# A change to a kernel

A Trainium2 kernel in raw Bass. Each change is traced through the code before it is run; then its result is given, and at the end why.

## The inputs

The reference program's inputs, by name, type and shape:

~~~text
x: float32 [64, 128, 128]
ctx_1024: float32 [64, 77, 128]
mask_Bx1xSxS2_ik1: int32 [64, 1, 128, 77]
L0_xattn_w_out: float32 [128, 128]
L0_xattn_b_out: float32 [128]
L0_ffn_router_w: float32 [16, 128]
L0_ffn_correction_bias: float32 [16]
L0_ffn_gate_w: float32 [16, 128, 32]
L0_ffn_up_w: float32 [16, 128, 32]
L0_ffn_down_w: float32 [16, 32, 128]
L0_ffn_shared_gate_w: float32 [256, 128]
L0_ffn_shared_up_w: float32 [256, 128]
L0_ffn_shared_down_w: float32 [128, 256]
L1_xattn_ln_m_g: float32 [128]
L1_xattn_ln_m_b: float32 [128]
L1_xattn_ln_l_g: float32 [128]
L1_xattn_ln_l_b: float32 [128]
L1_xattn_Wq: float32 [128, 1024]
L1_xattn_Wkv: float32 [128, 2048]
L1_xattn_Wout: float32 [1024, 128]
L1_ffn_w_gate: float32 [384, 128]
L1_ffn_w_up: float32 [384, 128]
L1_ffn_w_down: float32 [128, 384]
~~~

## The kernel

This version passes the check below. Parts that the changes do not touch are left out, as marked.

~~~python
from contextlib import ExitStack
import numpy as np
import concourse.bass as bass
from concourse import mybir
F32 = mybir.dt.float32
F32R = mybir.dt.float32r
BF16 = mybir.dt.bfloat16
I32 = mybir.dt.int32
I16 = mybir.dt.int16
U16 = mybir.dt.uint16
ALU = mybir.AluOpType
ACT = mybir.ActivationFunctionType
AX = mybir.AxisListType
RMAX = bass.bass_isa.ReduceOp.max
P = 128
EPS = 1e-5
MASKED = -(2.0 ** 73)
ROUND = 1.5 * 2.0 ** 23
# ... lines 19 to 71 left out
def staggered(eng, n, stages):
# ... lines 73 to 79 left out
    if n > 12:
        with eng.Fori(1, n // 6 - 1) as i:
# ... lines 82 to 85 left out
class Core:
    def __init__(self, nc, stack, clear=False):
        self.nc, self.stack = nc, stack
        self.sems = [] if clear else None
        if clear:
            stack.callback(self.clear)
    def clear(self):
        self.nc.clear_and_free_semaphores(self.sems)
        self.nc.all_engine_barrier()
    def sb(self, name, shape, dt):
        return self.stack.enter_context(self.nc.sbuf_tensor(name, shape, dt))
    def sem(self, name):
        if self.sems is not None:
# ... lines 99 to 165 stand in the diff
        n = jobs[0][1].shape[1]
        mean_gap = core.sb(name + "_mean_gap", [P, n], F32)
        var = core.sb(name + "_var", [P, n], F32)
        root = core.sb(name + "_root", [P, n], F32)
        first = core.sb(name + "_first", [P, n], F32)
        step = core.sem(name + "_vector_step")
        var_ready = core.sem(name + "_var_ready")
        rooted = core.sem(name + "_rooted")
        block = stack.enter_context(nc.Block())
        @block.vector
        def _(dve):
            steps, roots = 0, 0
            def then(instruction):
                nonlocal steps
                instruction.then_inc(step, 1)
                steps += 1
                dve.wait_ge(step, steps)
            for stats, mean, rstd, p, twice in jobs:
                gap, v, r, f, m = mean_gap[0:p, :], var[0:p, :], root[0:p, :], first[0:p, :], mean[0:p, :, 0]
                then(nc.vector.tensor_tensor(gap, stats[0:p, :, 1], stats[0:p, :, 4], ALU.subtract))
                then(nc.vector.tensor_tensor(gap, gap, gap, ALU.mult))
                then(nc.vector.tensor_tensor(m, stats[0:p, :, 1], stats[0:p, :, 4], ALU.add))
                then(nc.vector.tensor_scalar(m, m, 0.5, None, ALU.mult))
                then(nc.vector.tensor_tensor(v, stats[0:p, :, 2], stats[0:p, :, 5], ALU.add))
                then(nc.vector.tensor_scalar(gap, gap, 0.25, EPS, ALU.mult, ALU.add))
                then(nc.vector.scalar_tensor_tensor(v, v, 1.0 / P, gap, ALU.mult, ALU.add))
                nc.vector.tensor_scalar(v, v, 0.0, None, ALU.add).then_inc(var_ready, 1)
                roots += 1
                dve.wait_ge(rooted, roots)
                if not twice:
                    then(nc.vector.reciprocal(rstd[0:p, :, 0], r))
                    continue
                then(nc.vector.reciprocal(f, r))
                then(nc.vector.tensor_scalar(v, v, -EPS, None, ALU.add))
                then(nc.vector.tensor_tensor(v, v, f, ALU.mult))
                then(nc.vector.tensor_tensor(v, v, f, ALU.mult))
                nc.vector.tensor_scalar(v, v, EPS, None, ALU.add).then_inc(var_ready, 1)
                roots += 1
                dve.wait_ge(rooted, roots)
                then(nc.vector.reciprocal(r, r))
                then(nc.vector.tensor_tensor(rstd[0:p, :, 0], r, f, ALU.mult))
        @block.scalar
        def _(act):
            roots = 0
            for stats, mean, rstd, p, twice in jobs:
                for _ in range(1 + twice):
# ... lines 212 to 218 stand in the diff
    D = 128
    SCALE = float(1.0 / np.sqrt(np.float32(D)))
    with ExitStack() as stack:
        core = Core(nc, stack, clear=True)
        ctx = core.sb("a0_ctx", [S, 4, D], F32)
        mask = core.sb("a0_mask", [P, 4, S], I32)
        maskb = core.sb("a0_mask_bias", [P, 4, S], BF16)
        xn = core.sb("a0_xn", [P, D], F32)
        q_hi = core.sb("a0_q_hi", [P, 2, P], F32R)
# ... lines 228 to 230 left out
        kb_hi = core.sb("a0_k_by_head_hi", [P, 2, W], F32R)
        kb_lo = core.sb("a0_k_by_head_lo", [P, 2, W], F32R)
# ... lines 233 to 243 left out
        zeroed = core.sem("a0_zeroed")
# ... lines 245 to 247 left out
        turned = core.sem("a0_turned")
# ... lines 249 to 261 left out
        kept = core.sem("a0_turned_probs_kept")
# ... lines 263 to 267 left out
        TURN, PT, AV, SCORES = bank[0], bank[1:3], bank[3], bank[4:8]
        Y = AV[:, 128:256]
        block = stack.enter_context(nc.Block())
        @block.sync
        def _(sp):
            def load(b, k, first):
                if not first:
                    wait(sp, v_ready, b - 3)
                    wait(sp, ctx_stat_done, b - 3)
                    wait(sp, turned, b - 3)
                sp.dma_start(ctx[:, k, :], dram["ctx"][b]).then_inc(ctx_in[k], 16)
            def load_masks(i):
                sp.dma_start(mask[:, :, :], dram["mask"][bass.ds(4 * i, 4)].rearrange("b q s -> q b s")).then_inc(mask_in, 16)
# ... lines 281 to 291 stand in the diff
            nc.gpsimd.memset(ones[:, :, :, :], 1.0).then_inc(zeroed, 1)
            nc.gpsimd.memset(heads[:, :, :], 0.0).then_inc(zeroed, 1)
            pool.wait_ge(zeroed, 3)
            nc.gpsimd.tensor_tensor(heads[:, :, :], heads[:, :, :], T["headmask"][:, :].unsqueeze(2).to_broadcast([P, 4, S]), ALU.add).then_inc(zeroed, 1)
            pool.wait_ge(zeroed, 4)
            def by_head(t, p):
                wait(pool, masked, 4 * (t - 1))
                pool.wait_ge(k_hi_ready, t + 1)
                nc.gpsimd.tensor_tensor(kb_hi[:, p, :].rearrange("p (i s) -> p i s", i=4), k_hi[:, :].bitcast(F32).unsqueeze(1).to_broadcast([P, 4, S]),
                                        heads[:, :, :], ALU.mult).then_inc(kb_ready, 1)
                pool.wait_ge(k_lo_ready, t + 1)
                nc.gpsimd.tensor_tensor(kb_lo[:, p, :].rearrange("p (i s) -> p i s", i=4), k_lo[:, :].bitcast(F32).unsqueeze(1).to_broadcast([P, 4, S]),
# ... lines 304 to 311 left out
            def scale(n, half, p):
                pool.wait_ge(rden_done, 2 * n + half + 1)
                h = slice(8 * half, 8 * half + 8)
                nc.gpsimd.tensor_tensor(probs[:, p, h, :], probs[:, p, h, :], rden[:, h].unsqueeze(2).to_broadcast([P, 8, S]), ALU.mult).then_inc(scaled, 1)
# ... lines 316 to 328 left out
        def _(dve):
            dve.wait_ge(zeroed, 4)
            def normal_rows(t):
                wait(dve, turned, t)
                nc.vector.tensor_scalar(xn[:, :], T["x"][:, t, :], T["mean"][:, t, :], T["rstd"][:, t, :], ALU.subtract, ALU.mult).then_inc(xn_ready, 1)
# ... lines 334 to 340 left out
            def low_keys(t):
# ... lines 342 to 344 left out
                nc.vector.tensor_tensor(k_lo[:, :], TURN[:, P:P + S], k_hi[:, :].bitcast(F32), ALU.subtract).then_inc(k_lo_ready, 1)
            def low_queries(t, p):
                dve.wait_ge(q_hi_ready, t + 1)
                wait(dve, masked, 4 * (t - 1))
                nc.vector.tensor_tensor(q_lo[:, p, :], TURN[:, 0:P], q_hi[:, p, :].bitcast(F32), ALU.subtract).then_inc(q_lo_ready, 1)
            def keep_max(n, g):
                dve.wait_ge(masked, 4 * n + g + 1)
                nc.vector.tensor_reduce(negmax[:, 4 * g:4 * g + 4], SCORES[g][:, 0:W].rearrange("p (i s) -> p i s", i=4),
                                        AX.X, ALU.max, negate=True).then_inc(max_done, 1)
            def invert(n, half, p):
                h = slice(8 * half, 8 * half + 8)
                dve.wait_ge(exp_done, 4 * n + 2 * half + 2)
                nc.vector.tensor_reduce(den[:, h], probs[:, p, h, :], AX.X, ALU.add).then_inc(den_done, 1)
                dve.wait_ge(den_done, 2 * n + half + 1)
                nc.vector.reciprocal(rden[:, h], den[:, h]).then_inc(rden_done, 1)
            def add(b):
                dve.wait_ge(y_done, b + 1)
                nc.vector.tensor_tensor(T["x"][:, b, :], Y, T["x"][:, b, :], ALU.add).then_inc(x_ready, 1)
            def statistics(b):
                dve.wait_ge(x_ready, b + 1)
                nc.vector.bn_stats(T["x_stats"][:, b, :], T["x"][:, b, :])
# ... lines 366 to 437 left out
        def _(pe):
# ... lines 439 to 463 left out
            def turn_probs(m, g, p):
                pe.wait_ge(scaled, 2 * m + g // 2 + 1)
                wait(pe, kept, 4 * m + g - 1)
                for i in range(4):
                    mm = pe.transpose(PT[g % 2][0:S, i * P:(i + 1) * P], probs[:, p, 4 * g + i, :], T["ident"][:, :])
                mm.then_inc(probs_turned, 1)
            def weigh(m, half, k):
# ... lines 471 to 475 left out
                for i in range(2 * half, 2 * half + 2):
                    for g in range(4):
                        at = i * D + 32 * g
                        mm = pe.matmul(AV[32 * g:32 * g + 32, 0:128], v[:, k, :, :].rearrange("s i c -> s (i c)")[:, at:at + 32],
# ... lines 480 to 514 left out
def ffn0(nc, T, bank):
    NB = T["batches"]
    NG = NB // 4
    with ExitStack() as stack:
        core = Core(nc, stack)
# ... lines 520 to 529 left out
        gate = core.sb("f0_gate_sigmoid", [P, 2, 512], F32)
# ... lines 531 to 533 left out
        zeroed = core.sem("f0_zeroed")
        hi_ready = core.sem("f0_hi_ready")
# ... lines 536 to 549 left out
        COMB, GATE, UP, SPREAD, Y = bank[0], bank[2:4], bank[4:6], (bank[1], bank[6]), bank[7]
        block = stack.enter_context(nc.Block())
        @block.gpsimd
        def _(pool):
            nc.gpsimd.memset(combine[:, :, :, :], 0.0).then_inc(zeroed, 1)
        @block.vector
        def _(dve):
            dve.wait_ge(zeroed, 1)
            def add(b):
# ... lines 559 to 561 left out
            def statistics(b):
                dve.wait_ge(x_ready, 4 * b + 4)
                for k in range(4):
                    nc.vector.bn_stats(T["x_stats"][:, 4 * b + k, :], T["x"][:, 4 * b + k, :])
# ... lines 566 to 642 left out
        def _(pe):
            gu_hi, gu_lo = T["gate_up"]
# ... lines 645 to 658 left out
            def down(b, k, p):
# ... lines 660 to 663 left out
                for j in range(6):
                    mm = pe.matmul(Y[:, k * P:(k + 1) * P], hidden[:, p, j, k * P:(k + 1) * P], T["down"][:, j, :],
# ... lines 666 to 668 left out
            def step(late, b, n, t, p):
                for j in range(6):
# ... lines 671 to 674 left out
                    if n is not None and j == 1:
                        pe.wait_ge(comb_ready, n + 1)
                        wait(pe, comb_lo_ready, n)
                        for k in range(4):
                            mm = pe.transpose(COMB[:, k * P:(k + 1) * P], combine[:, k, :, :].rearrange("p r e -> p (r e)"), T["ident"][:, :])
                        mm.then_inc(comb_turned, 1)
            pipelined_deep(pe, NG, step)
def route_all(nc, core, T, bank, xT_all, above, share):
    NB = T["batches"]
    NG = NB // 4
# ... lines 685 to 699 left out
    turned = core.sem("fr_turned")
# ... lines 701 to 705 left out
    TURN, LOGITS = bank[0:2], bank[2:4]
    with nc.Block() as block:
        @block.scalar
        def _(act):
            nc.scalar.preload_act_table(ACT.Sigmoid)
            def step(b, n, p):
                q = 1 - p
                if n is not None:
                    act.wait_ge(turned, n + 1)
                    wait(act, logits_done, n - 1)
                    nc.scalar.copy(xT[:, q, :], TURN[q][:, :]).then_inc(xT_ready, 1)
                    nc.scalar.copy(xT_all[:, n, :], TURN[q][:, :]).then_inc(xT_kept, 1)
                if b is not None:
                    act.wait_ge(logits_done, b + 1)
                    nc.scalar.activation(score[:, bass.ds(4 * b, 4), :].rearrange("p b e -> p (b e)"),
                                         LOGITS[p][:, 0:64], ACT.Sigmoid).then_inc(score_ready, 1)
            pipelined(act, NG, step)
        @block.tensor
        def _(pe):
            def step(b, n, p):
                q = 1 - p
                if n is not None:
                    pe.wait_ge(xn_ready, 2 * n + 2)
                    wait(pe, xT_kept, n - 1)
                    for k in range(4):
                        mm = pe.transpose(TURN[q][:, k * P:(k + 1) * P], xn[:, q, k, :], T["ident"][:, :])
                    mm.then_inc(turned, 1)
                if b is not None:
                    pe.wait_ge(xT_ready, b + 1)
                    wait(pe, score_ready, b - 1)
                    for k in range(4):
                        mm = pe.matmul(LOGITS[p][:, 16 * k:16 * k + 16], xT[:, p, k * P:(k + 1) * P], T["router"][:, :], start=True, stop=True)
                    mm.then_inc(logits_done, 1)
            pipelined(pe, NG, step)
        @block.gpsimd
        def _(pool):
            def step(b, n, p):
                if n is None:
                    return
                wait(pool, turned, n - 1)
                rows, wide = bass.ds(4 * n, 4), [P, 4, P]
                nc.gpsimd.tensor_tensor(xn[:, 1 - p, :, :], T["x"][:, rows, :], T["mean"][:, rows, :].to_broadcast(wide), ALU.subtract).then_inc(xn_ready, 1)
                pool.wait_ge(xn_ready, 2 * n + 1)
                nc.gpsimd.tensor_tensor(xn[:, 1 - p, :, :], xn[:, 1 - p, :, :], T["rstd"][:, rows, :].to_broadcast(wide), ALU.mult).then_inc(xn_ready, 1)
            pipelined(pool, NG, step)
        @block.vector
        def _(dve):
            steps = 0
            def then(instruction):
                nonlocal steps
                instruction.then_inc(route_step, 1)
                steps += 1
# ... lines 758 to 760 left out
            def route(H, score, biased, left, top8, over, tie, above, share, hi2, lo2, best, second, third):
                wide = [P, H, 16]
                then(V.tensor_tensor(biased[:, :, :], score[:, :, :], T["router_bias"][:, :].unsqueeze(1).to_broadcast(wide), ALU.add))
# ... lines 764 to 779 left out
                tri = T["tri"][:, :, :].unsqueeze(1).to_broadcast([P, H, 4, 4])
# ... lines 781 to 793 left out
                kept = rank[:, :].unsqueeze(2).to_broadcast([P, 4 * H, 4])
# ... lines 795 to 810 left out
                then(V.tensor_tensor_scan(place.rearrange("p b e -> p (b e)"), T["blockstart"][:, 0:16 * H],
                                          equal.rearrange("p b e -> p (b e)"), 0.0, ALU.mult, ALU.add))
# ... lines 813 to 826 left out
            for part in range(4):
                H = NB // 4
# ... lines 829 to 832 left out
def attention1(nc, dram, T, bank):
    NB = T["batches"]
    S = 77
    BLOCKS = ((0, P), (P, S))
    J = P + S
    with ExitStack() as stack:
        core = Core(nc, stack, clear=True)
# ... lines 840 to 855 left out
        zeroed = core.sem("a1_zeroed")
        cn_ready = core.sem("a1_cn_ready")
        xn_ready = core.sem("a1_xn_ready")
        turned = core.sem("a1_turned")
# ... lines 860 to 880 left out
        TURN, GB, VB, SCORES, PT, NUM = bank[0], bank[1], bank[2], bank[3:5], bank[5:7], bank[7]
        BY_ACT = (1, 4, 6)
        def kept(eng, m, s):
# ... lines 884 to 889 left out
        block = stack.enter_context(nc.Block())
        @block.sync
        def _(sp):
            sp.dma_start(ctx[:, 0, :], dram["ctx"][0]).then_inc(ctx_in[0], 16)
            sp.dma_start(ctx[:, 1, :], dram["ctx"][1]).then_inc(ctx_in[1], 16)
            def park(b):
                sp.wait_ge(x_ready, b + 1)
                sp.dma_start(dram["x_parked"][b], T["x"][:, b, :]).then_inc(parked, 16)
            def load(b, k):
                sp.wait_ge(cn_ready, b - 1)
                sp.dma_start(ctx[:, k, :], dram["ctx"][b]).then_inc(ctx_in[k], 16)
            load(2, 0)
            load(3, 1)
            with sp.Fori(2, NB // 2) as pair:
                for k in range(2):
                    load(2 * pair + k, k)
                    park(2 * pair + k - 4)
            for b in range(NB - 4, NB):
                park(b)
            sp.wait_ge(parked, 16 * NB)
        @block.gpsimd
        def _(pool):
            nc.gpsimd.memset(kv[:, :, :], 0.0).then_inc(zeroed, 1)
            def scale(n, s):
                pool.wait_ge(rden_done, 8 * n + s + 1)
                nc.gpsimd.tensor_tensor(probs[:, s % 4, :, :], probs[:, s % 4, :, :],
                                        rden[:, 2 * s:2 * s + 2].unsqueeze(2).to_broadcast([P, 2, J]), ALU.mult).then_inc(scaled, 1)
            def step(late, n, t, p):
                if n is not None:
                    for s in range(8):
                        scale(n, s)
            pipelined_wide(pool, NB, step)
        @block.vector
        def _(dve):
# ... lines 924 to 948 left out
                    nc.vector.tensor_scalar(kv[:, p, at:at + length], TURN[:, at:at + length], T["ln_cols"][:, 2 * k:2 * k + 1],
                                            T["ln_cols"][:, 2 * k + 1:2 * k + 2], ALU.mult, ALU.add).then_inc(kv_ready, 1)
# ... lines 951 to 960 left out
            def add(b):
# ... lines 962 to 1053 left out
        def _(pe):
            pe.wait_ge(zeroed, 1)
            def scores(n, s, p):
# ... lines 1057 to 1060 left out
                for i in range(2):
                    h = slice((2 * s + i) * P, (2 * s + i + 1) * P)
                    mm = three_products(pe, SCORES[s % 2][:, 256 * i:256 * i + J + 1], (g_hi[:, h], g_lo[:, h]),
                                        (kv_hi[:, p, :], kv_lo[:, p, :]), True, True)
                mm.then_inc(scores_done, 1)
            def turn_probs(m, s):
# ... lines 1067 to 1071 left out
                for k, (at, rows) in enumerate(BLOCKS):
                    for i in range(2):
                        mm = pe.transpose(PT[s % 2][0:rows, (2 * k + i) * P:(2 * k + i + 1) * P], probs[:, s % 4, i, at:at + rows], T["ident"][:, :])
                mm.then_inc(probs_turned, 1)
            def weigh(m, s, p):
# ... lines 1077 to 1080 left out
                for k, (_, rows) in enumerate(BLOCKS):
                    for e in range(2):
                        mm = pe.matmul(NUM[64 * e:64 * e + 64, (s % 4) * P:(s % 4 + 1) * P], v[0:rows, p, k, 2 * s + e, :],
                                       turnedP[0:rows, s % 4, k, e, :], start=(k == 0), stop=(k == 1))
                mm.then_inc(av_done, 1)
            def values(n, j, p):
# ... lines 1087 to 1091 left out
                three_products(pe, VB[0:rows, :], (kv_hi[:, p, at:at + rows], kv_lo[:, p, at:at + rows]),
                               (T["wv"][0][:, w], T["wv"][1][:, w]), True, True).then_inc(v_done, 1)
            def queries(n, c, p):
# ... lines 1095 to 1097 left out
                for i in range(4):
                    mm = pe.matmul(GB[:, i * P:(i + 1) * P], T["m"][:, 4 * c + i, :], kv[:, p, 0:P], start=True, stop=True)
                mm.then_inc(g_done, 1)
            def turn_rows(t):
# ... lines 1102 to 1106 left out
                pe.transpose(TURN[:, P:J], cn[:, :], T["ident"][0:S, 0:S]).then_inc(turned, 1)
            def project(b, t):
# ... lines 1109 to 1111 left out
                for k in range(8):
                    mm = pe.matmul(TURN[:, 384:512], oT[:, k, :], T["w_out1"][:, k, :], start=(k == 0), stop=(k == 7))
                mm.then_inc(y_done, 1)
# ... lines 1115 to 1136 left out
def global_scale(nc, name, top, T, bank, parts):
    n = len(parts)
    with ExitStack() as stack:
        core = Core(nc, stack)
        row = core.sb(name + "_row_max", [P, n], F32)
        peak = core.sb(name + "_peak", [P, 1], F32)
        wide = core.sb(name + "_peak_wide", [P, P], F32)
        scaled = core.sb(name + "_peak_scaled", [P, n], F32)
        reduced = core.sem(name + "_reduced")
        turned = core.sem(name + "_turned")
        peak_ready = core.sem(name + "_peak_ready")
        widened = core.sem(name + "_widened")
        spread = core.sem(name + "_spread")
# ... lines 1150 to 1152 left out
        block = stack.enter_context(nc.Block())
        @block.vector
        def _(dve):
            for k, (maxima, _, _, _) in enumerate(parts):
                nc.vector.tensor_reduce(row[:, k:k + 1], maxima, AX.XY if len(maxima.shape) == 3 else AX.X, ALU.max).then_inc(reduced, 1)
            dve.wait_ge(turned, 1)
            nc.vector.tensor_reduce(peak[0:n, :], bank[0][0:n, 0:P], AX.X, ALU.max).then_inc(peak_ready, 1)
            dve.wait_ge(peak_ready, 1)
            nc.vector.tensor_copy(wide[0:n, :], peak[0:n, :].to_broadcast([n, P])).then_inc(widened, 1)
            dve.wait_ge(spread, 1)
            for k, (_, step, _, factor) in enumerate(parts):
                source = bank[1][:, k:k + 1]
                if factor is not None:
                    nc.vector.tensor_tensor(scaled[:, k:k + 1], source, factor, ALU.mult).then_inc(scaled_ready, 1)
                    dve.wait_ge(scaled_ready, 1)
                    source = scaled[:, k:k + 1]
                nc.vector.tensor_scalar(step, source, 1.0 / 32767.0, 1e-12, ALU.mult, ALU.max).then_inc(clamped, 1)
            for k, (_, step, inverse, factor) in enumerate(parts):
                dve.wait_ge(clamped, k + 1)
                nc.vector.reciprocal(inverse, step).then_inc(inverted, 1)
                if factor is not None:
                    dve.wait_ge(inverted, k + 1)
                    nc.vector.tensor_tensor(inverse, inverse, factor, ALU.mult)
        @block.tensor
        def _(pe):
            pe.wait_ge(reduced, n)
# ... lines 1179 to 1253 stand in the diff
    with ExitStack() as kept:
        core = Core(nc, kept)
        W = T["ffn1"]
        codes = T["x"][:, 0:NB // 2, :].bitcast(I16).rearrange("p (g b) c -> p g (b c)", b=2)
        spare = T["x"][:, 32:64, :].rearrange("p b c -> p (b c)").rearrange("p (n k c) -> p n k c", n=4, k=2)
        peaks = core.sb("f1_row_peaks", [P, NG, 3], F32)
        scales = {n: (core.sb(f"f1_{n}_step", [P, 1], F32), core.sb(f"f1_{n}_inverse", [P, 1], F32))
                  for n in ("x", "gate", "up", "gated", "o")}
        scales["gate16"] = core.sb("f1_gate_and_sigmoid_step", [P, 1], F32)
# ... lines 1263 to 1266 left out
        global_scale(nc, "f1_x", kept, T, bank, [(T["row_max"][:, :, 0], *pair("x"), None)])
        quantise_x(nc, T, W, bank, codes, peaks, scales)
        global_scale(nc, "f1_gu", kept, T, bank, [(peaks[:, :, 0], *pair("gate"), None), (peaks[:, :, 1], *pair("up"), None)])
        gated = core.sb("f1_gated", [P, NG * 3, 512], F32)
        up = core.sb("f1_up_codes", [P, NG * 3, 512], I16)
        gate_and_up(nc, T, W, bank, codes, spare, peaks, scales, gated, up)
        global_scale(nc, "f1_gd", kept, T, bank, [(peaks[:, :, :], *pair("gated"), scales["gate16"][:, :])])
        with nc.Block() as block:
            @block.vector
            def _(dve):
                nc.vector.tensor_tensor(both[:, :], scales["gated"][0][:, :], scales["up"][0][:, :], ALU.mult)
# ... lines 1278 to 1280 left out
def row_peaks(nc, T):
    with ExitStack() as stack:
        core = Core(nc, stack)
        step = core.sem("fp_peak_step")
        block = stack.enter_context(nc.Block())
        @block.vector
        def _(dve):
            top, low, mean, rstd = (T[n][:, :, 0] for n in ("row_max", "row_min", "mean", "rstd"))
            nc.vector.tensor_tensor(top, top, mean, ALU.subtract).then_inc(step, 1)
            nc.vector.tensor_tensor(low, mean, low, ALU.subtract).then_inc(step, 1)
            dve.wait_ge(step, 2)
            nc.vector.tensor_tensor(top, top, low, ALU.max).then_inc(step, 1)
            dve.wait_ge(step, 3)
            nc.vector.tensor_tensor(top, top, rstd, ALU.mult).then_inc(step, 1)
            dve.wait_ge(step, 4)
def quantise_x(nc, T, W, bank, codes, peaks, scales):
    NG = codes.shape[1]
    with ExitStack() as stack:
        core = Core(nc, stack)
# ... lines 1300 to 1306 left out
        turned = core.sem("fq_turned")
        kept = core.sem("fq_codes_kept")
        xq_ready = core.sem("fq_x_ready")
        hi_ready = core.sem("fq_hi_ready")
# ... lines 1311 to 1313 left out
        TURN, OUT = bank[0:2], bank[2:8]
        TRIPLES = T["psum"][:, 2:5, :], T["psum"][:, 5:8, :]
        step_x, inverse_x = scales["x"]
        block = stack.enter_context(nc.Block())
        @block.vector
        def _(dve):
            def peak(b, k):
                dve.wait_ge(product_done, 2 * b + k + 1)
                nc.vector.tensor_reduce(peaks[:, b, k:k + 1], TRIPLES[k], AX.XY, ALU.max, apply_absolute_value=True).then_inc(peak_done, 1)
            def step(late, b, n, t, p):
                if b is not None:
                    peak(b, 0)
                if n is not None:
                    dve.wait_ge(hi_ready, n + 1)
                    if late is not None:
                        wait(dve, product_done, 2 * late + 2)
                    nc.vector.tensor_tensor(lo[:, 1 - p, :], xq[:, 1 - p, :], hi[:, 1 - p, :].bitcast(F32), ALU.subtract).then_inc(lo_ready, 1)
                if b is not None:
                    peak(b, 1)
            pipelined_deep(dve, NG, step)
        @block.gpsimd
        def _(pool):
            def step(b, n, p):
                if n is None:
                    return
                wait(pool, turned, n - 1)
                rows, wide = bass.ds(4 * n, 4), [P, 4, P]
                nc.gpsimd.tensor_tensor(xn[:, 1 - p, :, :], T["x"][:, rows, :], T["mean"][:, rows, :].to_broadcast(wide), ALU.subtract).then_inc(centred, 1)
                pool.wait_ge(centred, n + 1)
                nc.gpsimd.tensor_tensor(xn[:, 1 - p, :, :], xn[:, 1 - p, :, :], T["rstd"][:, rows, :].to_broadcast(wide), ALU.mult).then_inc(normal, 1)
            pipelined(pool, NG, step)
# ... lines 1345 to 1369 left out
        def _(pe):
            def turn(t, p):
                pe.wait_ge(normal, t + 1)
                wait(pe, kept, t - 1)
                for k in range(4):
                    mm = pe.transpose(TURN[p][:, k * P:(k + 1) * P], xn[:, p, k, :], T["ident"][:, :])
                mm.then_inc(turned, 1)
            def products(b, k, p):
                wait(pe, peak_done, 2 * b - 1 + k)
                for m in range(3):
                    mm = three_products(pe, OUT[3 * k + m][:, :], (W["gu"][0][:, k, m, :], W["gu"][1][:, k, m, :]),
# ... lines 1381 to 1392 left out
def gate_and_up(nc, T, W, bank, codes, spare, peaks, scales, gated, up):
    NG = codes.shape[1]
    with ExitStack() as stack:
        core = Core(nc, stack)
# ... lines 1397 to 1401 left out
        gate = spares[:, 3:5, :].rearrange("p n c -> p (n c)").bitcast(I16).rearrange("p (n c) -> p n c", n=4)
        sig_codes = spares[:, 5:7, :].rearrange("p n c -> p (n c)").bitcast(U16).rearrange("p (n c) -> p n c", n=4)
        xq_ready = core.sem("fg_x_ready")
        hi_ready = core.sem("fg_hi_ready")
# ... lines 1406 to 1414 left out
        block = stack.enter_context(nc.Block())
# ... lines 1416 to 1469 left out
        def _(pe):
            def products(k, g, m):
                if m % 3 == 0:
                    pe.wait_ge(lo_ready, g + 1)
                j = m % 3
                x_parts = (hi[:, m // 3, :], lo[:, m // 3, :])
                wait(pe, gate_ready, k - 2)
                three_products(pe, GATE[j][:, :], (W["gu"][0][:, 0, j, :], W["gu"][1][:, 0, j, :]), x_parts, True, True).then_inc(gate_done, 1)
                wait(pe, up_ready, k - 2)
                three_products(pe, UP[j][:, :], (W["gu"][0][:, 1, j, :], W["gu"][1][:, 1, j, :]), x_parts, True, True).then_inc(up_done, 1)
            staggered(pe, 3 * NG, [(0, products)])
# ... lines 1481 to 1483 left out
        core = Core(nc, stack)
# ... lines 1485 to 1487 left out
        block = stack.enter_context(nc.Block())
        @block.scalar
        def _(act):
            def rounded(k, g, m):
                wait(act, o_ready, k - 2)
                nc.scalar.activation(q[:, m % 3, :], gated[:, k, :], ACT.Identity, scale=scales["gated"][1][:, :]).then_inc(q_ready, 1)
            staggered(act, NK, [(0, rounded)])
        @block.vector
        def _(dve):
            def multiply(k, g, m):
                dve.wait_ge(q_ready, k + 1)
                nc.vector.tensor_tensor(gated[:, k, :], up[:, k, :], q[:, m % 3, :], ALU.mult).then_inc(o_ready, 1)
            def peak(k, g, m):
                dve.wait_ge(o_ready, k + 1)
                nc.vector.tensor_reduce(peaks[:, g, m % 3:m % 3 + 1], gated[:, k, :], AX.X, ALU.max, apply_absolute_value=True)
            staggered(dve, NK, [(0, multiply), (1, peak)])
def project(nc, dram, W, bank, scales, o, spare, out):
    NG = o.shape[1] // 3
    with ExitStack() as stack:
        core = Core(nc, stack)
# ... lines 1508 to 1515 left out
        x_in = [core.sem(f"fp_x_in{k}") for k in range(2)]
        Y = bank[0:2]
        block = stack.enter_context(nc.Block())
        @block.scalar
        def _(act):
            def rounded(k, g, m):
                wait(act, q_ready, k - 5)
                nc.scalar.activation(t[:, m, :], o[:, k, :], ACT.Identity, scale=scales["o"][1][:, :]).then_inc(t_ready, 1)
            staggered(act, 3 * NG, [(0, rounded)])
        @block.vector
        def _(dve):
# ... lines 1527 to 1531 left out
            def add(b, p):
# ... lines 1533 to 1535 left out
                dve.wait_ge(x_in[p], turn + 16)
                nc.vector.tensor_tensor(y[:, p, :, :], Y[p][:, :].rearrange("p (k c) -> p k c", k=4), x[:, p, :, :], ALU.add).then_inc(sum_ready, 1)
# ... lines 1538 to 1544 left out
        def _(pe):
            def step(b, n, p):
                if b is None:
                    return
                pe.wait_ge(q_ready, 3 * b + 3)
                wait(pe, sum_ready, b - 1)
                for k in range(4):
                    for j in range(3):
                        mm = pe.matmul(Y[p][:, k * P:(k + 1) * P], q[:, p, j, k * P:(k + 1) * P], W["down"][:, j, :],
                                       start=(j == 0), stop=(j == 2))
                mm.then_inc(y_done, 1)
            pipelined(pe, NG, step)
        @block.sync
        def _(sp):
            rows = lambda t, g: t[bass.ds(4 * g, 4)].rearrange("b t c -> t b c")
            def load(g, p):
                sp.dma_start(x[:, p, :, :], rows(dram["x_parked"], g)).then_inc(x_in[p], 16)
            def store(g, p):
                sp.wait_ge(sum_ready, g + 1)
                sp.dma_start(rows(out, g), y[:, p, :, :]).then_inc(stored[p], 16)
# ... lines 1565 to 1573 left out
            for p in range(2):
                sp.wait_ge(stored[p], 16 * (NG // 2))
def build(nc, dram, out, stop_after=9):
    NB = dram["x"].shape[0]
    with ExitStack() as top:
        core = Core(nc, top)
        psum = top.enter_context(nc.psum_tensor("bank", [P, 8, 512], F32))
        bank = [psum[:, k, :] for k in range(8)]
        T = {
            "batches": NB,
            "psum": psum,
            "x": core.sb("x", [P, max(NB, 64), P], F32),
            "ident": core.sb("ident", [P, P], F32),
            "identb": core.sb("identb", [P, P], BF16),
            "x_stats": core.sb("x_stats", [P, NB, 6], F32),
            "ctx_stats": core.sb("ctx_stats", [P, NB, 6], F32),
            "mean": core.sb("x_mean", [P, NB, 1], F32),
            "ctx_mean": core.sb("ctx_mean", [P, NB, 1], F32),
            "rstd": core.sb("x_rstd", [P, NB, 1], F32),
            "ctx_rstd": core.sb("ctx_rstd", [P, NB, 1], F32),
            "row_max": core.sb("x_row_max", [P, NB, 1], F32),
            "row_min": core.sb("x_row_min", [P, NB, 1], F32),
            "ffn1": {"gu": (core.sb("f1_gate_up_hi", [P, 2, 3, P], F32R), core.sb("f1_gate_up_lo", [P, 2, 3, P], F32R)),
                     "down": core.sb("f1_down", [P, 3, P], F32)},
        }
        with ExitStack() as mid:
# ... lines 1600 to 1610 stand in the diff
                "down": core.sb("down", [P, 6, P], F32),
                "router": core.sb("router", [P, 16], F32),
                "router_bias": core.sb("router_bias", [P, 16], F32),
                "w_out0": core.sb("w_out0", [P, P], F32),
                "bout_row": core.sb("bout_row", [P, P], F32),
                "w_out1": core.sb("w_out1", [P, 8, P], F32),
# ... lines 1617 to 1628 stand in the diff
            if stop_after >= 3:
                row_scales(nc, "rows2", [x_rows + (True,), ctx_rows + (False,)])
                attention1(nc, dram, T, bank)
        if stop_after >= 4:
            row_scales(nc, "rows3", [x_rows + (False,)])
            ffn1(nc, dram, T, bank, out)
            return
        with ExitStack() as s:
            done = s.enter_context(nc.semaphore("dump"))
            blk = s.enter_context(nc.Block())
            @blk.sync
            def _(sp):
                sp.dma_start(out.rearrange("b t c -> t b c"), T["x"][:, 0:NB, :]).then_inc(done, 16)
                sp.wait_ge(done, 16)
def kernel(**inputs):
# ... lines 1644 to 1648 left out
    nb = a["x"].shape[0]
    rows = _np.arange(128)
    tri = _np.tril(_np.ones((4, 4), _np.float32), -1)
# ... lines 1652 to 1673 left out
    dram = {k: nc.dram_tensor(f"in_{k}", v.shape, _mybir.dt.from_np(v.dtype), kind="ExternalInput").ap() for k, v in arrays.items()}
    out = nc.dram_tensor("out_x", (nb, 128, 128), _mybir.dt.from_np(_np.dtype("float32")), kind="ExternalOutput").ap()
    dram["x_parked"] = nc.dram_tensor("x_parked", (nb, 128, 128), _mybir.dt.float32, kind="Internal").ap()
# ... lines 1677 to 1679 left out
~~~

## The check

Each version is built for the chip and then run in the instruction-level simulator with its race detector on. The run must end, and the outputs must be finite and agree with the reference within bounds. A version can fail by a data race, a semaphore race, a deadlock, NaN or inf, wrong values, a read of memory that it has not written, or a refusal by the build. The simulator fills memory that was never written with NaN and refuses most reads of bytes that still belong to an earlier tile.

## Change 1, to the kernel above

~~~diff
--- before.py
+++ after.py
@@ -99,67 +99,137 @@
             self.sems.append(self.nc.alloc_semaphore(name=name))
             return self.sems[-1]
         return self.stack.enter_context(self.nc.semaphore(name))
-def load_and_prepare(nc, dram, T, bank):
-    NB = T["batches"]
+def later_weights(T, dram, raw):
+    return [(T["tri"], dram["tri"]), (T["expert_rows"], dram["expert_rows"]), (T["blockstart"], dram["blockstart"][:, 0:256]),
+            (T["router"], dram["router"]), (T["router_bias"], dram["router_bias"].partition_broadcast(P)),
+            (raw["gu"], dram["gate_up"].rearrange("c (s j h) -> c s j h", s=2, j=6)),
+            (T["down"], dram["down"].rearrange("(j h) c -> h j c", h=P)),
+            (raw["wq"], dram["wq"].rearrange("(h d) c -> d h c", d=64)), (raw["wk"], dram["wk"].rearrange("(h d) c -> d h c", d=64)),
+            (raw["wv"], dram["wv"]), (T["w_out1"], dram["w_out1"].rearrange("(j d) c -> d j c", d=P)), (T["ln_cols"], dram["ln_cols"])]
+def prepare_weights(nc, T, bank, raw, loaded, count):
     with ExitStack() as stack:
         core = Core(nc, stack)
-        wq = core.sb("wq_by_dim", [64, 16, P], F32)
-        wk = core.sb("wk_by_dim", [64, 16, P], F32)
-        wv = core.sb("wv_raw", [P, 1024], F32)
-        gu = core.sb("gate_up_raw", [P, 2, 6, P], F32)
-        x_in = [core.sem(f"x_in{k}") for k in range(4)]
-        w_in = core.sem("weights_in")
         wv_hi = core.sem("wv_hi_done")
         gu_hi = core.sem("gate_up_hi_done")
         qk_done = core.sem("qk_products_done")
         qk_kept = core.sem("qk_products_kept")
-        prepared = core.sem("prepared")
-        weights = [(T["headmask"], dram["headmask"]), (T["groupmask"], dram["groupmask"]),
-                   (T["tri"], dram["tri"]), (T["expert_rows"], dram["expert_rows"]), (T["blockstart"], dram["blockstart"]),
-                   (wq, dram["wq"].rearrange("(h d) c -> d h c", d=64)), (wk, dram["wk"].rearrange("(h d) c -> d h c", d=64)),
-                   (wv, dram["wv"]), (gu, dram["gate_up"].rearrange("c (s j h) -> c s j h", s=2, j=6)),
-                   (T["down"], dram["down"].rearrange("(j h) c -> h j c", h=P)), (T["router"], dram["router"]),
-                   (T["w_out0"], dram["w_out0"]), (T["w_out1"], dram["w_out1"].rearrange("(j d) c -> d j c", d=P)),
-                   (T["bout_row"][0:1, :], dram["b_out0"].unsqueeze(0)),
-                   (T["router_bias"], dram["router_bias"].partition_broadcast(P)),
-                   (T["ln_cols"], dram["ln_cols"])]
-        quantise_weights(nc, dram, T, T["ffn1"], bank, x_in, weights, w_in)
         block = stack.enter_context(nc.Block())
         @block.scalar
         def _(act):
-            act.wait_ge(w_in, 16 * len(weights))
-            nc.scalar.copy(T["wv"][0][:, :], wv[:, :]).then_inc(wv_hi, 1)
-            nc.scalar.copy(T["gate_up"][0][:, :, :, :], gu[:, :, :, :]).then_inc(gu_hi, 1)
+            act.wait_ge(loaded, 16 * count)
+            nc.scalar.copy(T["gate_up"][0][:, :, :, :], raw["gu"][:, :, :, :]).then_inc(gu_hi, 1)
+            nc.scalar.copy(T["wv"][0][:, :], raw["wv"][:, :]).then_inc(wv_hi, 1)
             for k in range(4):
                 act.wait_ge(qk_done, k + 1)
                 nc.scalar.activation(T["m"][:, 4 * k:4 * k + 4, :], bank[k][:, :].rearrange("p (h c) -> p h c", h=4), ACT.Copy, scale=64 ** -0.5).then_inc(qk_kept, 1)
-            act.wait_ge(prepared, 1)
         @block.tensor
         def _(pe):
-            pe.wait_ge(w_in, 16 * len(weights))
+            pe.wait_ge(loaded, 16 * count)
             for h in range(16):
-                mm = pe.matmul(bank[h // 4][:, (h % 4) * P:(h % 4 + 1) * P], wq[:, h, :], wk[:, h, :], start=True, stop=True)
+                mm = pe.matmul(bank[h // 4][:, (h % 4) * P:(h % 4 + 1) * P], raw["wq"][:, h, :], raw["wk"][:, h, :], start=True, stop=True)
                 if h % 4 == 3:
                     mm.then_inc(qk_done, 1)
         @block.vector
         def _(dve):
+            dve.wait_ge(loaded, 16 * count)
+            dve.wait_ge(gu_hi, 1)
+            nc.vector.tensor_tensor(T["gate_up"][1][:, :, :, :], raw["gu"][:, :, :, :], T["gate_up"][0][:, :, :, :].bitcast(F32), ALU.subtract)
+            dve.wait_ge(wv_hi, 1)
+            nc.vector.tensor_tensor(T["wv"][1][:, :], raw["wv"][:, :], T["wv"][0][:, :].bitcast(F32), ALU.subtract)
+def load_first(nc, dram, T, bank):
+    NB = T["batches"]
+    W = T["ffn1"]
+    with ExitStack() as stack:
+        core = Core(nc, stack)
+        raw = [core.sb(f"f1_{n}_raw", [P, 12, 32], F32) for n in ("gate", "up", "down")]
+        step = core.sb("f1_weight_step", [P, 3, 12], F32)
+        inverse = core.sb("f1_weight_inverse", [P, 3, 12], F32)
+        turned = core.sb("f1_weight_turned", [P, 2, 3, P], F32)
+        x_in = [core.sem(f"x_in{k}") for k in range(4)]
+        w_in = core.sem("f1_weights_in")
+        ident_in = core.sem("ident_in")
+        first_in = core.sem("first_weights_in")
+        w_out0_in = core.sem("w_out0_in")
+        zeroed = core.sem("zeroed")
+        chain = core.sem("f1_weight_step_done")
+        turn_done = core.sem("f1_weight_turn_done")
+        kept = core.sem("f1_weight_kept")
+        hi_ready = core.sem("f1_weight_hi_ready")
+        block = stack.enter_context(nc.Block())
+        @block.sync
+        def _(sp):
+            q = NB // 4
+            def load_x(k):
+                sp.dma_start(T["x"][:, k * q:(k + 1) * q, :],
+                             dram["x"][k * q:(k + 1) * q].rearrange("b t c -> t b c")).then_inc(x_in[k], 16)
+            load_x(0)
+            for k, name in enumerate(("w_gate", "w_up")):
+                sp.dma_start(raw[k][:, :, :].rearrange("p (j r) i -> p j (r i)", j=3), dram[name].rearrange("(j p) c -> p j c", p=P)).then_inc(w_in, 16)
+            sp.dma_start(raw[2][:, :, :].rearrange("p r i -> p (r i)"), dram["w_down"]).then_inc(w_in, 16)
+            load_x(1)
+            load_x(2)
+            load_x(3)
+            sp.dma_start(T["w_out0"][:, :], dram["w_out0"]).then_inc(w_out0_in, 16)
+            sp.wait_ge(w_out0_in, 16)
+        @block.vector
+        def _(dve):
+            steps = 0
+            def then(instruction):
+                nonlocal steps
+                instruction.then_inc(chain, 1)
+                steps += 1
+                dve.wait_ge(chain, steps)
             def statistics(k):
                 dve.wait_ge(x_in[k], 16)
                 with dve.Fori(k * NB // 16, (k + 1) * NB // 16) as i:
                     for b in range(4):
                         nc.vector.bn_stats(T["x_stats"][:, 4 * i + b, :], T["x"][:, 4 * i + b, :])
+            def quantise(k):
+                w = raw[k][:, :, :]
+                wide = lambda t: t[:, k, :].unsqueeze(2).to_broadcast([P, 12, 32])
+                then(nc.vector.tensor_reduce(step[:, k, :], w, AX.X, ALU.max, apply_absolute_value=True))
+                then(nc.vector.tensor_scalar(step[:, k, :], step[:, k, :], 1.0 / 7.0, 1e-12, ALU.mult, ALU.max))
+                then(nc.vector.reciprocal(inverse[:, k, :], step[:, k, :]))
+                then(nc.vector.tensor_tensor(w, w, wide(inverse), ALU.mult))
+                then(nc.vector.tensor_scalar(w, w, ROUND, -ROUND, ALU.add, ALU.add))
+                then(nc.vector.tensor_scalar(w, w, 7.0, -8.0, ALU.min, ALU.max))
+                then(nc.vector.tensor_tensor(w, w, wide(step), ALU.mult))
+            dve.wait_ge(ident_in, 16)
+            nc.vector.tensor_copy(T["identb"][:, :], T["ident"][:, :])
+            nc.vector.tensor_copy(T["onerow_f"][:, :], T["ident"][:, 0:1].to_broadcast([P, P]))
+            statistics(0)
+            dve.wait_ge(w_in, 48)
             for k in range(3):
+                quantise(k)
+            for k in range(2):
+                dve.wait_ge(hi_ready, k + 1)
+                nc.vector.tensor_tensor(W["gu"][1][:, k, :, :], turned[:, k, :, :], W["gu"][0][:, k, :, :].bitcast(F32), ALU.subtract)
+            for k in range(1, 4):
                 statistics(k)
-            dve.wait_ge(w_in, 16 * len(weights))
-            nc.vector.tensor_copy(T["identb"][:, :], T["ident"][:, :])
-            nc.vector.tensor_copy(T["onerow"][:, :, :], T["ident"][:, 0:16].unsqueeze(2).to_broadcast([P, 16, P]))
-            nc.vector.tensor_copy(T["onerow_f"][:, :], T["ident"][:, 0:1].to_broadcast([P, P]))
-            dve.wait_ge(wv_hi, 1)
-            nc.vector.tensor_tensor(T["wv"][1][:, :], wv[:, :], T["wv"][0][:, :].bitcast(F32), ALU.subtract)
-            dve.wait_ge(gu_hi, 1)
-            nc.vector.tensor_tensor(T["gate_up"][1][:, :, :, :], gu[:, :, :, :], T["gate_up"][0][:, :, :, :].bitcast(F32),
-                                    ALU.subtract).then_inc(prepared, 1)
-            statistics(3)
+        @block.tensor
+        def _(pe):
+            for k in range(3):
+                pe.wait_ge(chain, 7 * k + 7)
+                for j in range(3):
+                    mm = pe.transpose(bank[k][:, j * P:(j + 1) * P], raw[k][:, 4 * j:4 * j + 4, :].rearrange("p r i -> p (r i)"), T["ident"][:, :])
+                mm.then_inc(turn_done, 1)
+        @block.gpsimd
+        def _(pool):
+            nc.gpsimd.memset(T["bout_row"][:, :], 0.0).then_inc(zeroed, 1)
+        @block.scalar
+        def _(act):
+            act.dma_start(T["ident"][:, :], dram["ident"]).then_inc(ident_in, 16)
+            act.dma_start(T["headmask"][:, :], dram["headmask"]).then_inc(first_in, 16)
+            act.wait_ge(zeroed, 1)
+            act.dma_start(T["bout_row"][0:1, :], dram["b_out0"].unsqueeze(0)).then_inc(first_in, 16)
+            for k in range(2):
+                act.wait_ge(turn_done, k + 1)
+                nc.scalar.copy(turned[:, k, :, :], bank[k][:, 0:384].rearrange("p (j c) -> p j c", j=3)).then_inc(kept, 1)
+                act.wait_ge(kept, k + 1)
+                nc.scalar.copy(W["gu"][0][:, k, :, :], turned[:, k, :, :]).then_inc(hi_ready, 1)
+            act.wait_ge(turn_done, 3)
+            nc.scalar.copy(W["down"][:, :, :], bank[2][:, 0:384].rearrange("p (j c) -> p j c", j=3))
+            act.wait_ge(first_in, 32)
 def row_scales(nc, name, jobs):
     with ExitStack() as stack:
         core = Core(nc, stack)
@@ -212,7 +282,7 @@
                     roots += 1
                     act.wait_ge(var_ready, roots)
                     nc.scalar.activation(root[0:p, :], var[0:p, :], ACT.Sqrt).then_inc(rooted, 1)
-def attention0(nc, dram, T, bank):
+def attention0(nc, dram, T, bank, later, loaded):
     NB = T["batches"]
     S = 77
     W = 4 * S
@@ -281,11 +351,18 @@
             load_masks(0)
             for k in range(4):
                 load(k, k, True)
-            with sp.Fori(1, NB // 4) as i:
+            def refill(i):
                 sp.wait_ge(mask_ready, i)
                 load_masks(i)
                 for k in range(4):
                     load(4 * i + k, k, False)
+            spread = 7
+            for i in range(1, spread):
+                for to, source in later[2 * i - 2:2 * i]:
+                    sp.dma_start(to[tuple(slice(None) for _ in to.shape)], source).then_inc(loaded, 16)
+                refill(i)
+            with sp.Fori(spread, NB // 4) as i:
+                refill(i)
         @block.gpsimd
         def _(pool):
             nc.gpsimd.memset(v[:, :, :, :], 0.0).then_inc(zeroed, 1)
@@ -1179,75 +1256,6 @@
             pe.transpose(bank[0][0:n, 0:P], row[:, :], T["ident"][:, :]).then_inc(turned, 1)
             pe.wait_ge(widened, 1)
             pe.transpose(bank[1][:, 0:n], wide[0:n, :], T["ident"][0:n, 0:n]).then_inc(spread, 1)
-def quantise_weights(nc, dram, T, W, bank, x_in, weights, others_in):
-    NB = T["batches"]
-    with ExitStack() as stack:
-        core = Core(nc, stack)
-        raw = [core.sb(f"f1_{n}_raw", [P, 12, 32], F32) for n in ("gate", "up", "down")]
-        step = core.sb("f1_weight_step", [P, 3, 12], F32)
-        inverse = core.sb("f1_weight_inverse", [P, 3, 12], F32)
-        turned = core.sb("f1_weight_turned", [P, 2, 3, P], F32)
-        w_in = core.sem("f1_weights_in")
-        zeroed = core.sem("zeroed")
-        chain = core.sem("f1_weight_step_done")
-        turn_done = core.sem("f1_weight_turn_done")
-        kept = core.sem("f1_weight_kept")
-        hi_ready = core.sem("f1_weight_hi_ready")
-        block = stack.enter_context(nc.Block())
-        @block.sync
-        def _(sp):
-            for k, name in enumerate(("w_gate", "w_up")):
-                sp.dma_start(raw[k][:, :, :].rearrange("p (j r) i -> p j (r i)", j=3), dram[name].rearrange("(j p) c -> p j c", p=P)).then_inc(w_in, 16)
-            sp.dma_start(raw[2][:, :, :].rearrange("p r i -> p (r i)"), dram["w_down"]).then_inc(w_in, 16)
-            sp.dma_start(T["ident"][:, :], dram["ident"]).then_inc(w_in, 16)
-            q = NB // 4
-            for k in range(4):
-                sp.dma_start(T["x"][:, k * q:(k + 1) * q, :],
-                             dram["x"][k * q:(k + 1) * q].rearrange("b t c -> t b c")).then_inc(x_in[k], 16)
-        @block.vector
-        def _(dve):
-            steps = 0
-            def then(instruction):
-                nonlocal steps
-                instruction.then_inc(chain, 1)
-                steps += 1
-                dve.wait_ge(chain, steps)
-            dve.wait_ge(w_in, 64)
-            for k in range(3):
-                w = raw[k][:, :, :]
-                wide = lambda t: t[:, k, :].unsqueeze(2).to_broadcast([P, 12, 32])
-                then(nc.vector.tensor_reduce(step[:, k, :], w, AX.X, ALU.max, apply_absolute_value=True))
-                then(nc.vector.tensor_scalar(step[:, k, :], step[:, k, :], 1.0 / 7.0, 1e-12, ALU.mult, ALU.max))
-                then(nc.vector.reciprocal(inverse[:, k, :], step[:, k, :]))
-                then(nc.vector.tensor_tensor(w, w, wide(inverse), ALU.mult))
-                then(nc.vector.tensor_scalar(w, w, ROUND, -ROUND, ALU.add, ALU.add))
-                then(nc.vector.tensor_scalar(w, w, 7.0, -8.0, ALU.min, ALU.max))
-                then(nc.vector.tensor_tensor(w, w, wide(step), ALU.mult))
-            for k in range(2):
-                dve.wait_ge(hi_ready, k + 1)
-                nc.vector.tensor_tensor(W["gu"][1][:, k, :, :], turned[:, k, :, :], W["gu"][0][:, k, :, :].bitcast(F32), ALU.subtract)
-        @block.tensor
-        def _(pe):
-            for k in range(3):
-                pe.wait_ge(chain, 7 * k + 7)
-                for j in range(3):
-                    mm = pe.transpose(bank[k][:, j * P:(j + 1) * P], raw[k][:, 4 * j:4 * j + 4, :].rearrange("p r i -> p (r i)"), T["ident"][:, :])
-                mm.then_inc(turn_done, 1)
-        @block.gpsimd
-        def _(pool):
-            nc.gpsimd.memset(T["bout_row"][:, :], 0.0).then_inc(zeroed, 1)
-        @block.scalar
-        def _(act):
-            act.wait_ge(zeroed, 1)
-            for dst, src in weights:
-                act.dma_start(dst[tuple(slice(None) for _ in dst.shape)], src).then_inc(others_in, 16)
-            for k in range(2):
-                act.wait_ge(turn_done, k + 1)
-                nc.scalar.copy(turned[:, k, :, :], bank[k][:, 0:384].rearrange("p (j c) -> p j c", j=3)).then_inc(kept, 1)
-                act.wait_ge(kept, k + 1)
-                nc.scalar.copy(W["gu"][0][:, k, :, :], turned[:, k, :, :]).then_inc(hi_ready, 1)
-            act.wait_ge(turn_done, 3)
-            nc.scalar.copy(W["down"][:, :, :], bank[2][:, 0:384].rearrange("p (j c) -> p j c", j=3))
 def ffn1(nc, dram, T, bank, out):
     NB = T["batches"]
     NG = NB // 4
@@ -1600,11 +1608,9 @@
             core = Core(nc, mid)
             T.update({
                 "headmask": core.sb("headmask", [P, 4], F32),
-                "groupmask": core.sb("groupmask", [P, 4], F32),
                 "tri": core.sb("tri", [P, 4, 4], F32),
-                "blockstart": core.sb("blockstart", [P, 1024], F32),
+                "blockstart": core.sb("blockstart", [P, 256], F32),
                 "expert_rows": core.sb("expert_rows", [48, 4, P], F32),
-                "onerow": core.sb("onerow", [P, 16, P], BF16),
                 "onerow_f": core.sb("onerow_f", [P, P], F32),
                 "wv": (core.sb("wv_hi", [P, 1024], F32R), core.sb("wv_lo", [P, 1024], F32R)),
                 "gate_up": (core.sb("gate_up_hi", [P, 2, 6, P], F32R), core.sb("gate_up_lo", [P, 2, 6, P], F32R)),
@@ -1617,12 +1623,18 @@
                 "ln_cols": core.sb("ln_cols", [P, 4], F32),
                 "m": core.sb("wq_wk", [P, 16, P], F32),
             })
-            load_and_prepare(nc, dram, T, bank)
+            load_first(nc, dram, T, bank)
             x_rows = (T["x_stats"], T["mean"], T["rstd"], P)
             ctx_rows = (T["ctx_stats"], T["ctx_mean"], T["ctx_rstd"], 77)
             row_scales(nc, "rows0", [x_rows + (False,)])
-            if stop_after >= 1:
-                attention0(nc, dram, T, bank)
+            with ExitStack() as early:
+                core = Core(nc, early)
+                raw = {"wq": core.sb("wq_by_dim", [64, 16, P], F32), "wk": core.sb("wk_by_dim", [64, 16, P], F32),
+                       "wv": core.sb("wv_raw", [P, 1024], F32), "gu": core.sb("gate_up_raw", [P, 2, 6, P], F32)}
+                loaded = core.sem("later_weights_in")
+                later = later_weights(T, dram, raw)
+                attention0(nc, dram, T, bank, later, loaded)
+                prepare_weights(nc, T, bank, raw, loaded, len(later))
             if stop_after >= 2:
                 row_scales(nc, "rows1", [x_rows + (False,)])
                 ffn0(nc, T, bank)
~~~

### Trace

**Step 1, the hunks in order.**
- `load_and_prepare` is split. `later_weights` lists 12 (target, source) pairs. `prepare_weights` uses `raw`, `loaded`, banks 0-3, `gu_hi`, `wv_hi`, `qk_done`, `qk_kept`. `load_first` takes the old quantisation, the x loads and statistics, plus `ident_in`, `first_in`, `w_out0_in`.
- `attention0` gains `later, loaded`. Its SP loop is peeled for trips 1 to 6, with two later DMAs before each refill.
- `quantise_weights` goes.
- `groupmask` and `onerow` go, and `blockstart` shrinks from 1024 to 256 columns.
- `build` calls `load_first`, `row_scales`, then under `early` allocates the raw buffers, runs `attention0` and `prepare_weights`. The `stop_after >= 1` test goes.

**Step 2, do all weights still arrive?** The old list had 16 entries. `headmask` and `bout_row` are now issued by ACT, and `w_out0` by SP. `groupmask` is dropped. The other twelve are tri, expert_rows, blockstart, router, router_bias, gu, down, wq, wk, wv, w_out1, ln_cols. The slices `later[2 * i - 2:2 * i]` for i = 1 to 6 are 0:2, 2:4, up to 10:12. All twelve go out, and `16 * count` is 192, the full sum. `loaded` is shared by DMAs in flight, but every wait asks for the total, so no partial count can meet it early.

**Step 3, `blockstart` at 256 columns.** The reader is `T["blockstart"][:, 0:16 * H]` with `H = NB // 4`, so NB must be at most 64. NB is an input size. `spare = T["x"][:, 32:64, :]` must lie beyond `codes`, which holds `T["x"][:, 0:NB // 2, :]`, so NB cannot exceed 64. At NB = 256, `gated` [P, NG * 3, 512] would also need 393216 bytes a partition, which no partition has. With NB = 64, H = 16 and 16 * H = 256: exactly in bounds. NB // 4 = 16 also leaves the peeled loop a tail of trips 7 to 15.

**Step 4, `load_first`, DMA waits.**
- SP issues x quarter 0, three `w_in` DMAs, quarters 1 to 3, and `w_out0`. DVE waits `x_in[k]` at 16 each and `w_in` at 48, the full value of three. SP waits for `w_out0_in`.
- ACT issues ident with `ident_in`, and headmask and bout_row with `first_in`. The closing `act.wait_ge(first_in, 32)` covers both.
- The memset of `bout_row` increments `zeroed`, and ACT waits for 1 before the DMA over row 0. The rows cannot be overwritten late.

Does PE read `ident` without a wait of its own? Its first wait is `chain >= 7`. Those increments come from DVE instructions issued after `dve.wait_ge(ident_in, 16)`, so the order is carried through DVE.

**Step 5, the DVE chain by hand.** `quantise(0)` has seven `then` calls, chain 1 to 7, each awaited. `quantise(1)` ends at 14 and `quantise(2)` at 21. PE waits for 7, 14, 21 and transposes raw[k] into bank k. DVE does not touch raw[k] again. ACT waits turn_done 1, copies bank 0 to `turned[:, 0]`, waits kept 1, writes gu hi, and hi_ready becomes 1. DVE's subtraction waits for hi_ready 1 and reads both. For k = 1 the counts are 2. ACT then waits turn_done 3 and reads bank 2. PE needs nothing from DVE after chain 21, and of the other engines in this chain ACT needs only PE, so no cycle forms.

**Step 6, statistics.** `statistics(0)` covers i in 0 to 3, rows 0 to 15. The last call covers i in 12 to 15, rows 48 to 63. Each follows its x_in wait. The `x_stats` columns are disjoint and are read only by the next block, `row_scales`.

**Step 7, the peeled SP loop.** Can a Python integer go where a loop register stood? `load_masks(0)` already passes 0 to `bass.ds`, and `load(k, k, True)` indexes `dram["ctx"]` with an integer. `wait` with integers is used elsewhere, for example `wait(pe, kept, 4 * m + g - 1)`, though its body is left out. Trip i = 1 waits mask_ready 1, loads masks 4 to 7, then ctx 4 with `v_ready` at 1. Trip 6 loads batches 24 to 27, and the loop takes 7, ending with 60 to 63. The consumers' counts are unchanged. The extra DMAs carry no wait, so SP cannot stall on a new condition.

**Step 8, do the later DMAs overwrite something live in attention0?** The raw buffers are allocated in `early` before attention0's own, and live until `prepare_weights` ends. They may lie where `load_first` had its buffers, but every DMA of that block was awaited and its block closed. Does attention0 read a T target of the later list? The printed lines use headmask, x, x_stats, mean, rstd and ident. The left-out lines may name others, `onerow` or `groupmask` too; no printed line does.

**Step 9, clearing of semaphores.** `attention0` clears `self.sems`, its own list. `loaded` belongs to `Core(nc, early)`, made without `clear`, so it is not in that list. Late increments after attention0's end therefore survive, and 192 can be reached in `prepare_weights`.

**Step 10, `prepare_weights`.** ACT, PE and DVE each wait `loaded` at 192. PE fills banks 0 to 3 by h // 4; ACT waits qk_done k + 1 before reading bank k, while PE is then in a later bank. DVE subtracts after gu_hi and wv_hi, in ACT's order of production. The removed `act.wait_ge(prepared, 1)` guarded no ACT access. wq and wk both start at partition 0 with 64 rows. The banks come from attention0, whose block is closed and which passes an all-engine barrier. The T-only targets such as router are covered by the same 192 before ffn0.

**Step 11, space.** The raws add 8192 + 8192 + 4096 + 6144 = 26624 bytes during attention0. The dropped constants return 3072 + 4096 + 16. Net growth is about 19 KiB. The full attention0 total cannot be formed; the printed tensors alone leave wide room below 208 KiB.

**Step 12, weighing.** No fault was found. The riskiest new accesses are the DMAs left in flight across attention0's end, closed by `act.wait_ge(loaded, 16 * count)` and its two siblings. What remains uncertain is a hidden reader of a dropped or late tensor, and space. The forecast is a pass.

Verdict before the run: it passes the check (chance of passing: 85 in 100).

### Result

The version passed the check. It also gave the right result on a Trainium2 chip.

## Why change 1 passed

A near version failed with a semaphore race:

~~~text
SemaphoreRace: SP (I-419) waits for semaphore $106 first_weights_in >= 16, which can be met by Activation (I-405) (incremented it to 16) and also by SP (I-59) (incremented it to 48): on hardware the wait may pass after either.
~~~

From that version to this one:

~~~diff
--- before.py
+++ after.py
@@ -150,4 +150,5 @@
         ident_in = core.sem("ident_in")
         first_in = core.sem("first_weights_in")
+        w_out0_in = core.sem("w_out0_in")
         zeroed = core.sem("zeroed")
         chain = core.sem("f1_weight_step_done")
@@ -169,6 +170,6 @@
             load_x(2)
             load_x(3)
-            sp.dma_start(T["w_out0"][:, :], dram["w_out0"]).then_inc(first_in, 16)
-            sp.wait_ge(first_in, 16)
+            sp.dma_start(T["w_out0"][:, :], dram["w_out0"]).then_inc(w_out0_in, 16)
+            sp.wait_ge(w_out0_in, 16)
         @block.vector
         def _(dve):
@@ -229,5 +230,5 @@
             act.wait_ge(turn_done, 3)
             nc.scalar.copy(W["down"][:, :, :], bank[2][:, 0:384].rearrange("p (j c) -> p j c", j=3))
-            act.wait_ge(first_in, 48)
+            act.wait_ge(first_in, 32)
 def row_scales(nc, name, jobs):
     with ExitStack() as stack:
~~~

The place where `load_first` could most easily have broken is the counting of its small weight loads. ACT issues `headmask` and `bout_row` on `first_in`; SP issues `w_out0`. In the near version SP also used `first_in` and then ran `sp.wait_ge(first_in, 16)`, while ACT waited for 48.

The message shows the fault: the wait for 16 "can be met by Activation (I-405)" and also by SP (I-59). So SP could pass on an ACT load while `w_out0` was still in flight. ACT's wait for 48, the sum of all three, was the full total; the message does not complain of it.

Now `w_out0` increments `w_out0_in` alone, so `sp.wait_ge(w_out0_in, 16)` can be met only by that DMA. `first_in` has two DMAs and one wait, `act.wait_ge(first_in, 32)`, the full total.

The rule behind the message: an increment that a wait does not count must be ordered after the wait, or after the increments that the wait counts. The DMA page gives the chip side: two DMAs in flight on one semaphore can fill each other's count, and only the full sum proves that the data landed. `loaded` keeps to it too, with 12 DMAs and waits for 192.

The trace in hindsight. The forecast was right. Step 4 decided it: it gave each DMA group's waits, 48 for three `w_in`, 32 for two `first_in`, and SP's own wait for `w_out0_in`. It did not say that a shared semaphore with a partial wait was the risk, and step 12 ranked the `loaded` DMAs as riskiest instead.

Recounted: 16 * 12 = 192, 16 * H = 256, raws 26624 bytes, dropped constants 3072 + 4096 + 16 = 7184, net 19440.

Steps 7 and 8 rested on left-out lines: the body of `wait`, and other readers of `onerow`, `groupmask` or late targets. Step 11 left the space total unformed. The pass settles these doubts for the checker, and the right result on the chip supports it.

To carry over. When a change splits weight loads between two issuing engines, list for each semaphore every DMA that increments it and every wait on it, and check that each wait asks for the full sum of those DMAs, or that every increment it leaves out is ordered after the wait or after the increments it counts.
